# A change to a kernel

A Trainium2 kernel in Tile for eight cores. Each change is traced through the code before it is run; then its result is given, and at the end why.

## The inputs

From the reference program:

~~~python
kernel_name = 'mk_prb_d1_jaxref_r8_6bd542'
~~~

The reference program's inputs, by name, type and shape, before any split over the cores:

~~~text
L0_attn_x: bfloat16 [8, 512, 128]
L0_attn_delta: bfloat16 [128, 2, 1]
L0_attn_alpha: bfloat16 [128, 2, 1]
L0_attn_beta: bfloat16 [128, 2, 1]
L0_attn_gamma: bfloat16 [128, 2]
L0_attn_omega: bfloat16 [128]
L0_ffn_Wg: bfloat16 [4, 128, 4]
L0_ffn_bg: bfloat16 [4, 4]
L0_ffn_W1: bfloat16 [4, 128, 512]
L0_ffn_b1: bfloat16 [4, 512]
L0_ffn_W2: bfloat16 [4, 512, 128]
L0_ffn_b2: bfloat16 [4, 128]
~~~

## The kernel

This version passes the check below.

~~~python
from contextlib import ExitStack
import concourse.bass as bass
from concourse import mybir
from concourse.kernels.custom_comms.operand import get_peer_info
from concourse.libnrt import ArmIdentity
from concourse.masks import make_identity
BF = mybir.dt.bfloat16
F32 = mybir.dt.float32
ALU = mybir.AluOpType
ACTF = mybir.ActivationFunctionType
ENG = mybir.EngineType
P = 128
C = 4
E = 4
J = 4
R = 4
ORDER = (1, 2, 3, 0)
LASTE = ORDER[-1]
ARMS = 128
def input_shard_spec():
    return {"L0_attn_x": (("core_a", "core_b", "hbm"), None, None)}
def rank0_of(arm):
    base = arm.logical - arm.logical % 8
    for k in range(ARMS):
        a = ArmIdentity(k, n=ARMS)
        if a.logical == base:
            return a.pa
    raise AssertionError
def kernel(tc, ins, outs):
    nc = tc.nc
    out = outs[0]
    with ExitStack() as ctx:
        const = ctx.enter_context(tc.sbuf_pool(name="const", bufs=1))
        work = ctx.enter_context(tc.sbuf_pool(name="work", bufs=2))
        hpool = ctx.enter_context(tc.sbuf_pool(name="hpool", bufs=6))
        ps_h = ctx.enter_context(tc.psum_pool(name="ps_h", bufs=4))
        ps_y = ctx.enter_context(tc.psum_pool(name="ps_y", bufs=2))
        ps_c = ctx.enter_context(tc.psum_pool(name="ps_c", bufs=1))
        ps_m = ctx.enter_context(tc.psum_pool(name="ps_m", bufs=1))
        x_sb = const.tile([P, C, P], BF, name="x_sb")
        xin = ins["L0_attn_x"][0].rearrange("(p c) d -> p c d", c=C)
        w1 = const.tile([P, E, 512], BF, name="w1")
        w2 = const.tile([P, E, J, P], BF, name="w2")
        prm = const.tile([P, 9], BF, name="prm")
        b1 = const.tile([P, E, J], BF, name="b1")
        wg = const.tile([P, R, E], BF, name="wg")
        bgb = const.tile([P, R, E], BF, name="bgb")
        b2r = const.tile([P, P], BF, name="b2r")
        bd = const.tile([P, C, P], BF, name="bd")
        ident = const.tile([P, P], BF, name="ident")
        every = [const.tile([P, 7, 256], BF, name=f"every{h}") for h in range(2)]
        def load_w(e):
            nc.sync.dma_start(w1[:, e, :], ins["L0_ffn_W1"][e])
            nc.sync.dma_start(w2[:, e], ins["L0_ffn_W2"][e].rearrange("(p j) h -> p j h", j=J))
        nc.sync.dma_start(x_sb[:, 0:2, :], xin[:, 0:2, :])
        nc.sync.dma_start(x_sb[:, 2:4, :], xin[:, 2:4, :])
        load_w(ORDER[0])
        nc.sync.dma_start(b1[:], ins["L0_ffn_b1"].rearrange("e (p j) -> p e j", j=J))
        nc.sync.dma_start(wg[:], ins["L0_ffn_Wg"].rearrange("r h e -> h r e"))
        nc.sync.dma_start(bgb[:].rearrange("p r e -> p (r e)"), ins["L0_ffn_bg"].rearrange("(o r) e -> o (r e)", o=1).to_broadcast([P, R * E]))
        nc.sync.dma_start(prm[:, 0:2], ins["L0_attn_delta"].rearrange("d n o -> d (n o)"))
        nc.sync.dma_start(prm[:, 2:4], ins["L0_attn_alpha"].rearrange("d n o -> d (n o)"))
        load_w(ORDER[1])
        nc.sync.dma_start(prm[:, 4:6], ins["L0_attn_beta"].rearrange("d n o -> d (n o)"))
        nc.sync.dma_start(prm[:, 6:8], ins["L0_attn_gamma"][:, :])
        nc.sync.dma_start(prm[:, 8:9], ins["L0_attn_omega"].rearrange("(d o) -> d o", o=1))
        warm = const.tile([P, P], BF, name="warm")
        nc.vector.memset(warm[:], 0.0)
        eps = const.tile([P, 1], F32, name="eps")
        nc.vector.memset(eps[:], 1e-5)
        nc.vector.memset(b2r[:], 0.0)
        make_identity(nc, ident[:])
        nc.vector.memset(every[0][:], 0.0)
        nc.gpsimd.memset(every[1][:], 0.0)
        nc.gpsimd.memset(bd[:], 0.0)
        sel = const.tile([P, P], BF, name="sel")
        nc.gpsimd.memset(sel[:], 0.0)
        for g in range(4):
            nc.gpsimd.memset(sel[32 * g : 32 * g + 1, :], 1.0)
        cwpad = const.tile([P, C, 32], BF, name="cwpad")
        nc.gpsimd.memset(cwpad[:], 0.0)
        for g in range(4):
            nc.sync.dma_start(b2r[32 * g : 32 * g + E, :], ins["L0_ffn_b2"][:, :])
        load_w(ORDER[2])
        load_w(ORDER[3])
        cc = ctx.enter_context(tc.collective(replica_groups=[list(range(8))], shared_outs=[every[0][:], every[1][:]], sems=2))
        b1f = const.tile([P, E, J], F32, name="b1f")
        curbank = ps_c.tile([P, 512], F32, name="curbank")
        curps = [curbank[:, h * 256 : h * 256 + 256] for h in range(2)]
        base = const.tile([P, C, P], F32, name="base")
        xn = const.tile([P, C, P], BF, name="xn")
        q = const.tile([P, 2], F32, name="q")
        cf = const.tile([P, 3], F32, name="cf")
        diag = const.tile([P, 3, P], BF, name="diag")
        sc = const.tile([P, 2, 512], BF, name="sc")
        xt = const.tile([P, P, C], BF, name="xt")
        xt2 = xt[:].rearrange("h p c -> h (p c)")
        ms = tc.manual_schedule(engines={ENG.PE, ENG.Activation, ENG.DVE})
        ctx.enter_context(ms)
        wps = ps_m.tile([P, 4, P], F32, name="wps", tag="m")
        for i in range(9):
            nc.tensor.matmul(wps[:], warm[:], warm[:].rearrange("p (o m) -> p o m", o=1).to_broadcast([P, 4, P]), start=(i == 0), stop=(i == 8), skip_group_check=True)
        gdum = work.tile([P, 1], F32, name="gdum")
        nc.scalar.activation(gdum[:], eps[:], ACTF.Sqrt)
        st = work.tile([P, C, 6], F32, name="st")
        mv = work.tile([P, C, 2], F32, name="mv")
        rstd = work.tile([P, C], F32, name="rstd")
        for half in range(2):
            cs = (2 * half, 2 * half + 1)
            for c in cs:
                nc.vector.bn_stats(st[:, c, :], x_sb[:, c, :])
            for c in cs:
                nc.vector.bn_aggr(mv[:, c, :], st[:, c, :])
            nc.scalar.activation(rstd[:, cs[0] : cs[0] + 2], mv[:, cs[0] : cs[0] + 2, 1], ACTF.Sqrt, bias=eps[:])
        for half in range(2):
            cs = (2 * half, 2 * half + 1)
            nc.vector.reciprocal(rstd[:, cs[0] : cs[0] + 2], rstd[:, cs[0] : cs[0] + 2])
            for c in cs:
                nc.vector.tensor_scalar(xn[:, c, :], x_sb[:, c, :], mv[:, c, 0:1], rstd[:, c : c + 1], ALU.subtract, ALU.mult)
        nc.scalar.activation(gdum[:], eps[:], ACTF.Gelu_apprx_tanh)
        curT = None
        def new_cur():
            nonlocal curT
            curT = work.tile([P, 512], BF, name="curT")
        def tr(src_c, half, first=False):
            for i in range(2):
                nc.tensor.matmul(curps[half][:, i * P : (i + 1) * P], src_c(2 * half + i), ident[:], start=(first and half == 0 and i == 0), stop=True, skip_group_check=True)
        def copy_cur(half):
            nc.vector.tensor_copy(curT[:, half * 256 : half * 256 + 256], curps[half])
        new_cur()
        for half in range(2):
            tr(lambda c: xn[:, c, :], half, first=True)
            copy_cur(half)
            if half == 0:
                nc.vector.tensor_copy(b1f[:], b1[:])
        units = []
        for e in ORDER:
            if e in (ORDER[0], LASTE):
                for half in range(2):
                    for j in range(J):
                        units.append((e, j, half))
            else:
                for j in range(J):
                    units.append((e, j, None))
        NU = len(units)
        all_units = [(r,) + u for r in range(R) for u in units]
        hps = {}
        cur_of = {}
        ytile = {}
        cwt = {}
        def span(half):
            return (0, 512) if half is None else (half * 256, half * 256 + 256)
        def emit_w1(k):
            r, e, j, half = all_units[k]
            a, b = span(half)
            t = ps_h.tile([P, 512], F32, name="h_ps")
            nc.tensor.matmul(t[:, 0 : b - a], w1[:, e, j::J], curT[:, a:b], start=True, stop=True)
            hps[k] = t
        hmt = {}
        cwb = {}
        def emit_act(k):
            r, e, j, half = all_units[k]
            a, b = span(half)
            hm = hpool.tile([P, 512], BF, name="hm")
            nc.scalar.activation(hm[:, 0 : b - a], hps.pop(k)[:, 0 : b - a], ACTF.Gelu_apprx_tanh, bias=b1f[:, e, j : j + 1])
            hmt[k] = hm
        def emit_scale(k):
            r, e, j, half = all_units[k]
            sm = hpool.tile([P, 256], BF, name="sm")
            (nc.gpsimd if j < 2 else nc.vector).tensor_tensor(sm[:], hmt[k][:, 0:256], cwb[r][:, half * 256 : half * 256 + 256], ALU.mult)
            hmt[k] = sm
        def emit_w2(k):
            r, e, j, half = all_units[k]
            hm = hmt.pop(k)
            if e == LASTE and r < R - 1:
                nc.tensor.matmul(curps[half], w2[:, e, j, :], hm[:], start=False, stop=True, skip_group_check=True)
                return
            key = (r, e, half if e == LASTE else None)
            first = key not in ytile
            if first:
                ytile[key] = ps_y.tile([P, C, P], F32, name="y_ps")
            y = ytile[key]
            a, b = span(half)
            cs = range(a // P, b // P)
            for c in cs:
                yc = c - (2 * half if e == LASTE else 0)
                nc.tensor.matmul(y[:, yc, :], hm[:, c * P - a : c * P - a + P], w2[:, e, j, :], start=(first and c == cs[0]), stop=(j == J - 1), skip_group_check=True)
        lgps = {}
        def emit_logits(r, half):
            if half == 0:
                lgps[r] = ps_m.tile([P, C, E], F32, name="lg_ps", tag="m")
            for c in (2 * half, 2 * half + 1):
                nc.tensor.matmul(lgps[r][:, c, :], curT[:, c * P : (c + 1) * P], wg[:, r, :], start=(c == 0), stop=True, skip_group_check=True)
        gate = {}
        def emit_gate1(r):
            lg = work.tile([P, C, E], F32, name="lg")
            nc.vector.tensor_tensor(lg[:], lgps[r][:], bgb[:, r : r + 1, :].to_broadcast([P, C, E]), ALU.add)
            hi = work.tile([P, C, 2], F32, name="hi")
            lo = work.tile([P, C, 2], F32, name="lo")
            nc.vector.tensor_tensor(hi[:], lg[:, :, 0:2], lg[:, :, 2:4], ALU.max)
            nc.vector.tensor_tensor(lo[:], lg[:, :, 0:2], lg[:, :, 2:4], ALU.min)
            m = work.tile([P, C, 4], F32, name="m")
            nc.vector.tensor_tensor(m[:, :, 0], hi[:, :, 0], hi[:, :, 1], ALU.max)
            nc.vector.tensor_tensor(m[:, :, 1], hi[:, :, 0], hi[:, :, 1], ALU.min)
            nc.vector.tensor_tensor(m[:, :, 2], lo[:, :, 0], lo[:, :, 1], ALU.max)
            nc.vector.tensor_tensor(m[:, :, 1], m[:, :, 1], m[:, :, 2], ALU.max)
            nc.vector.tensor_tensor(m[:, :, 2], m[:, :, 0], m[:, :, 1], ALU.add)
            d = work.tile([P, C, E], F32, name="d")
            nc.vector.scalar_tensor_tensor(d[:], lg[:], 2.0, m[:, :, 2:3].to_broadcast([P, C, E]), ALU.mult, ALU.subtract)
            msk = work.tile([P, C, E], F32, name="msk")
            nc.vector.tensor_tensor(msk[:], lg[:], m[:, :, 1:2].to_broadcast([P, C, E]), ALU.is_ge)
            gate[r] = (d, msk)
        def emit_gate_act(r):
            d, msk = gate[r]
            t = work.tile([P, C, E], F32, name="t")
            nc.scalar.activation(t[:], d[:], ACTF.Tanh, scale=0.5)
            gate[r] = (t, msk)
        def emit_gate2(r):
            t, msk = gate[r]
            nc.vector.tensor_scalar(t[:], t[:], 0.5, 0.5, ALU.mult, ALU.add)
            cw = work.tile([P, C, E], F32, name="cw")
            nc.vector.tensor_tensor(cw[:], t[:], msk[:], ALU.mult)
            nc.vector.tensor_copy(cwpad[:, :, 0:E], cw[:])
            gate[r] = cw
        def emit_bd():
            ct = work.tile([P, C, 32], BF, name="ct")
            nc.vector.transpose(ct[:], cwpad[:])
            for g in range(4):
                gs = slice(32 * g, 32 * g + 32)
                nc.gpsimd.tensor_copy(bd[gs, :, gs], ct[gs, :, :])
        def emit_b2(half):
            nc.tensor.matmul(curps[half], b2r[:], bd[:, 2 * half : 2 * half + 2, :], start=False, stop=True, skip_group_check=True)
        def emit_cwb(r):
            t = ps_m.tile([P, 512], F32, name="cb_ps", tag="m")
            nc.tensor.matmul(t[:], sel[:], bd[:].rearrange("p c n -> p (c n)"), start=True, stop=True)
            s_ = work.tile([P, 512], BF, name="cwb")
            nc.vector.tensor_copy(s_[:], t[:])
            cwb[r] = s_
        bz = {}
        def emit_curtok(c):
            if c == 0:
                bz[0] = ps_m.tile([P, C, P], F32, name="bz", tag="m")
            nc.tensor.matmul(bz[0][:, c, :], curT[:, c * P : (c + 1) * P], ident[:], start=(c == 0), stop=False, skip_group_check=True)
        def emit_bz():
            for c in range(C):
                nc.tensor.matmul(bz[0][:, c, :], bd[:, c, :], b2r[:], start=False, stop=True, skip_group_check=True)
        prod = {}
        def emit_prod(r, e):
            y = ytile[(r, e, None)]
            pr = work.tile([P, C, P], BF, name=f"pr{e}")
            nc.vector.tensor_tensor(pr[:], y[:], gate[r][:, :, e : e + 1].to_broadcast([P, C, P]), ALU.mult)
            prod[(r, e)] = pr
        def emit_sum(r, c):
            e = ORDER[2]
            if c == 0:
                prod[(r, "t")] = work.tile([P, C, P], BF, name="s012")
            nc.vector.scalar_tensor_tensor(prod[(r, "t")][:, c, :], ytile[(r, e, None)][:, c, :], gate[r][:, c, e : e + 1], S01[r][:, c, :], ALU.mult, ALU.add)
        def emit_add(r, a, b, name):
            s = work.tile([P, C, P], BF, name=name)
            nc.vector.tensor_tensor(s[:], a[:], b[:], ALU.add)
            return s
        S01 = {}
        zt = {}
        def attn_params():
            th = work.tile([P, 4], F32, name="th")
            nc.scalar.activation(th[:], prm[:, 0:4], ACTF.Tanh, scale=0.5)
            sg = work.tile([P, 4], F32, name="sg")
            nc.gpsimd.tensor_scalar(sg[:], th[:], 0.5, 0.5, ALU.mult, ALU.add)
            nc.gpsimd.tensor_tensor(q[:], sg[:, 0:2], sg[:, 2:4], ALU.mult)
            nc.gpsimd.tensor_scalar(q[:], q[:], -1.0, 1.0, ALU.mult, ALU.add)
            nc.gpsimd.tensor_tensor(cf[:, 0:2], sg[:, 0:2], prm[:, 4:6], ALU.mult)
            nc.gpsimd.tensor_tensor(cf[:, 0:2], cf[:, 0:2], prm[:, 6:8], ALU.mult)
            nc.gpsimd.tensor_scalar(cf[:, 0:2], cf[:, 0:2], 0.5 * (0.5**0.5), None, ALU.mult)
            nc.gpsimd.tensor_scalar(cf[:, 2:3], prm[:, 8:9], 0.5, None, ALU.mult)
            for n in range(3):
                nc.gpsimd.tensor_scalar(diag[:, n, :], ident[:], cf[:, n : n + 1], None, ALU.mult)
        def attn_scan(n):
            nc.vector.tensor_tensor_scan(sc[:, n, :], q[:, n : n + 1].to_broadcast([P, 512]), xt2, 0.0, ALU.mult, ALU.add)
        def attn_pe(c):
            if c == 0:
                zt["z"] = ps_m.tile([P, C, P], F32, name="z_ps", tag="m")
            for n in range(3):
                src = xt2 if n == 2 else sc[:, n, :]
                nc.tensor.matmul(zt["z"][:, c, :], src[:, c::C], diag[:, n, :], start=(c == 0 and n == 0), stop=(n == 2), skip_group_check=True)
        def attn_act():
            tz = work.tile([P, C, P], F32, name="tz")
            nc.scalar.activation(tz[:], zt["z"][:], ACTF.Tanh)
            zt["t"] = tz
        def attn_dve():
            tz = zt["t"]
            nc.vector.scalar_tensor_tensor(tz[:], tz[:], 1.0, zt["z"][:], ALU.add, ALU.mult)
            nc.gpsimd.tensor_tensor(base[:], x_sb[:], tz[:], ALU.add)
        res = [const.tile([P, 2, P], BF, name=f"res{h}") for h in range(2)]
        def final_half(half):
            y = ytile[(R - 1, LASTE, half)]
            cw = gate[R - 1]
            for i in range(2):
                c = 2 * half + i
                nc.vector.scalar_tensor_tensor(res[half][:, i, :], y[:, i, :], cw[:, c, LASTE : LASTE + 1], base[:, c, :], ALU.mult, ALU.add)
        LA = 4
        emit_w1(0)
        nc.gpsimd.tensor_copy(xt[:, :, 0:2], curT[:, 0:256].rearrange("h (c p) -> h p c", c=2))
        emit_w1(1)
        emit_logits(0, 0)
        emit_w1(2)
        emit_w1(3)
        emit_logits(0, 1)
        nc.gpsimd.tensor_copy(xt[:, :, 2:4], curT[:, 256:512].rearrange("h (c p) -> h p c", c=2))
        emit_gate1(0)
        NT = len(all_units)
        for k in range(NT):
            r, e, j, half = all_units[k]
            i = k % NU
            last = r == R - 1
            emit_act(k)
            if r == 0 and i == 1:
                attn_params()
            if i == 8:
                emit_gate_act(r)
                emit_gate2(r)
            if r == 2 and i == 11:
                attn_act()
                attn_dve()
            if last or i < 16:
                emit_w2(k)
                if k + LA < NT:
                    emit_w1(k + LA)
            else:
                if i == 16:
                    emit_sum(r, 0)
                    emit_sum(r, 1)
                emit_scale(k)
                if i == 20:
                    new_cur()
                    emit_sum(r, 2)
                    copy_cur(0)
                    emit_sum(r, 3)
                emit_w1(k + LA)
                if i in (17, 21):
                    emit_b2(i // 21)
                if i in (18, 22):
                    s012 = prod[(r, "t")]
                    tr(lambda c: s012[:, c, :], i // 22)
                if i == 18:
                    emit_w2(k - 2)
                if i == 19:
                    for kk in range(k - 2, k + 1):
                        emit_w2(kk)
                if i == 23:
                    emit_logits(r + 1, 0)
                if i >= 20:
                    emit_w2(k)
                if i == 23:
                    copy_cur(1)
            if i == 0 and r > 0:
                emit_logits(r, 1)
                emit_gate1(r)
            if r == 2 and 4 <= i <= 7:
                attn_pe(i - 4)
            if last and 3 <= i <= 6:
                emit_curtok(i - 3)
            if r == 0 and i == 5:
                attn_scan(0)
            if r == 1 and i == 5:
                attn_scan(1)
            if i == 9:
                emit_bd()
                emit_prod(r, ORDER[0])
            if i == 11:
                emit_prod(r, ORDER[1])
                S01[r] = emit_add(r, prod[(r, ORDER[0])], prod[(r, ORDER[1])], "s01")
            if last:
                if i == 12:
                    emit_bz()
                    nc.vector.tensor_tensor(base[:], base[:], bz[0][:], ALU.add)
                    nc.vector.tensor_tensor(base[:], base[:], S01[r][:], ALU.add)
                if i == 15:
                    emit_prod(r, ORDER[2])
                    nc.vector.tensor_tensor(base[:], base[:], prod[(r, ORDER[2])][:], ALU.add)
                if i in (19, 23):
                    final_half(i // 23)
                continue
            if i == 11:
                emit_cwb(r)
        for arm in tc.SwitchCoreId([ENG.Pool], n=ARMS):
            rank = arm.logical % 8
            root = rank0_of(arm)
            if rank == 0:
                cc.wait_entry_barrier(synchronizes=[])
                for h in range(2):
                    cc.wait_inc(cc.sems[h], sum(bin(m).count("1") for m in masks_to(arm)), acquire=[every[h][:]])
            else:
                info = get_peer_info(arm.pa, root)
                for h in range(2):
                    cc.remote_dma(every[h][:, rank - 1, :], res[h][:].rearrange("p c h -> p (c h)"), remote_sem=cc.sems[h], pid=info.peer_pid, routing_id=info.peer_routing_id, dma_engine_mask=info.peer_dma_mask)
        outv = out.rearrange("b (p c) d -> p b (c d)", c=C)
        for h in range(2):
            cols = slice(h * 256, h * 256 + 256)
            nc.scalar.dma_start(outv[:, 0, cols], res[h][:].rearrange("p c h -> p (c h)"))
            nc.sync.dma_start(outv[:, 1:8, cols], every[h][:])
def masks_to(root_arm):
    res = []
    for k in range(ARMS):
        a = ArmIdentity(k, n=ARMS)
        if a.logical // 8 == root_arm.logical // 8 and a.logical % 8:
            res.append(get_peer_info(a.pa, root_arm.pa).peer_dma_mask)
    assert len(res) == 7
    return res
~~~

## The check

Each version is built for the chip and then run in the instruction-level simulator with its race detector on. The run must end, and the outputs must be finite and agree with the reference within bounds. A version can fail by a data race, a semaphore race, a deadlock, NaN or inf, wrong values, a read of memory that it has not written, or a refusal by the build. The simulator fills memory that was never written with NaN and refuses most reads of bytes that still belong to an earlier tile. Tile gives a tile its slot at its first write; tiles of one tag take their slots in the order in which the code first writes them, while other ready work may be reordered; a deadlock over slots is found when the kernel is built.

## Change 1, to the kernel above

~~~diff
--- before.py
+++ after.py
@@ -36,7 +36,6 @@
         ps_h = ctx.enter_context(tc.psum_pool(name="ps_h", bufs=4))
         ps_y = ctx.enter_context(tc.psum_pool(name="ps_y", bufs=2))
         ps_c = ctx.enter_context(tc.psum_pool(name="ps_c", bufs=1))
-        ps_m = ctx.enter_context(tc.psum_pool(name="ps_m", bufs=1))
         x_sb = const.tile([P, C, P], BF, name="x_sb")
         xin = ins["L0_attn_x"][0].rearrange("(p c) d -> p c d", c=C)
         w1 = const.tile([P, E, 512], BF, name="w1")
@@ -85,8 +84,8 @@
         load_w(ORDER[3])
         cc = ctx.enter_context(tc.collective(replica_groups=[list(range(8))], shared_outs=[every[0][:], every[1][:]], sems=2))
         b1f = const.tile([P, E, J], F32, name="b1f")
-        curbank = ps_c.tile([P, 512], F32, name="curbank")
-        curps = [curbank[:, h * 256 : h * 256 + 256] for h in range(2)]
+        curt = [ps_c.tile([P, 256], F32, name=f"curps{h}") for h in range(2)]
+        curps = [t[:] for t in curt]
         base = const.tile([P, C, P], F32, name="base")
         xn = const.tile([P, C, P], BF, name="xn")
         q = const.tile([P, 2], F32, name="q")
@@ -97,7 +96,7 @@
         xt2 = xt[:].rearrange("h p c -> h (p c)")
         ms = tc.manual_schedule(engines={ENG.PE, ENG.Activation, ENG.DVE})
         ctx.enter_context(ms)
-        wps = ps_m.tile([P, 4, P], F32, name="wps", tag="m")
+        wps = ps_y.tile([P, 4, P], F32, name="wps", tag="y")
         for i in range(9):
             nc.tensor.matmul(wps[:], warm[:], warm[:].rearrange("p (o m) -> p o m", o=1).to_broadcast([P, 4, P]), start=(i == 0), stop=(i == 8), skip_group_check=True)
         gdum = work.tile([P, 1], F32, name="gdum")
@@ -124,7 +123,7 @@
             curT = work.tile([P, 512], BF, name="curT")
         def tr(src_c, half, first=False):
             for i in range(2):
-                nc.tensor.matmul(curps[half][:, i * P : (i + 1) * P], src_c(2 * half + i), ident[:], start=(first and half == 0 and i == 0), stop=True, skip_group_check=True)
+                nc.tensor.matmul(curps[half][:, i * P : (i + 1) * P], src_c(2 * half + i), ident[:], start=(first and i == 0), stop=True, skip_group_check=True)
         def copy_cur(half):
             nc.vector.tensor_copy(curT[:, half * 256 : half * 256 + 256], curps[half])
         new_cur()
@@ -153,7 +152,7 @@
         def emit_w1(k):
             r, e, j, half = all_units[k]
             a, b = span(half)
-            t = ps_h.tile([P, 512], F32, name="h_ps")
+            t = ps_h.tile([P, 512], F32, name="h_ps", tag="h")
             nc.tensor.matmul(t[:, 0 : b - a], w1[:, e, j::J], curT[:, a:b], start=True, stop=True)
             hps[k] = t
         hmt = {}
@@ -167,7 +166,7 @@
         def emit_scale(k):
             r, e, j, half = all_units[k]
             sm = hpool.tile([P, 256], BF, name="sm")
-            (nc.gpsimd if j < 2 else nc.vector).tensor_tensor(sm[:], hmt[k][:, 0:256], cwb[r][:, half * 256 : half * 256 + 256], ALU.mult)
+            (nc.gpsimd if j == 0 else nc.vector).tensor_tensor(sm[:], hmt[k][:, 0:256], cwb[r][:, half * 256 : half * 256 + 256], ALU.mult)
             hmt[k] = sm
         def emit_w2(k):
             r, e, j, half = all_units[k]
@@ -178,7 +177,7 @@
             key = (r, e, half if e == LASTE else None)
             first = key not in ytile
             if first:
-                ytile[key] = ps_y.tile([P, C, P], F32, name="y_ps")
+                ytile[key] = ps_y.tile([P, C, P], F32, name="y_ps", tag="y")
             y = ytile[key]
             a, b = span(half)
             cs = range(a // P, b // P)
@@ -188,7 +187,7 @@
         lgps = {}
         def emit_logits(r, half):
             if half == 0:
-                lgps[r] = ps_m.tile([P, C, E], F32, name="lg_ps", tag="m")
+                lgps[r] = ps_y.tile([P, C, E], F32, name="lg_ps", tag="y")
             for c in (2 * half, 2 * half + 1):
                 nc.tensor.matmul(lgps[r][:, c, :], curT[:, c * P : (c + 1) * P], wg[:, r, :], start=(c == 0), stop=True, skip_group_check=True)
         gate = {}
@@ -231,7 +230,7 @@
         def emit_b2(half):
             nc.tensor.matmul(curps[half], b2r[:], bd[:, 2 * half : 2 * half + 2, :], start=False, stop=True, skip_group_check=True)
         def emit_cwb(r):
-            t = ps_m.tile([P, 512], F32, name="cb_ps", tag="m")
+            t = ps_y.tile([P, 512], F32, name="cb_ps", tag="y")
             nc.tensor.matmul(t[:], sel[:], bd[:].rearrange("p c n -> p (c n)"), start=True, stop=True)
             s_ = work.tile([P, 512], BF, name="cwb")
             nc.vector.tensor_copy(s_[:], t[:])
@@ -239,7 +238,7 @@
         bz = {}
         def emit_curtok(c):
             if c == 0:
-                bz[0] = ps_m.tile([P, C, P], F32, name="bz", tag="m")
+                bz[0] = ps_h.tile([P, C, P], F32, name="bz", tag="h")
             nc.tensor.matmul(bz[0][:, c, :], curT[:, c * P : (c + 1) * P], ident[:], start=(c == 0), stop=False, skip_group_check=True)
         def emit_bz():
             for c in range(C):
@@ -278,7 +277,7 @@
             nc.vector.tensor_tensor_scan(sc[:, n, :], q[:, n : n + 1].to_broadcast([P, 512]), xt2, 0.0, ALU.mult, ALU.add)
         def attn_pe(c):
             if c == 0:
-                zt["z"] = ps_m.tile([P, C, P], F32, name="z_ps", tag="m")
+                zt["z"] = ps_h.tile([P, C, P], F32, name="z_ps", tag="h")
             for n in range(3):
                 src = xt2 if n == 2 else sc[:, n, :]
                 nc.tensor.matmul(zt["z"][:, c, :], src[:, c::C], diag[:, n, :], start=(c == 0 and n == 0), stop=(n == 2), skip_group_check=True)
@@ -318,7 +317,7 @@
             if i == 8:
                 emit_gate_act(r)
                 emit_gate2(r)
-            if r == 2 and i == 11:
+            if r == 2 and i == 13:
                 attn_act()
                 attn_dve()
             if last or i < 16:
@@ -330,35 +329,43 @@
                     emit_sum(r, 0)
                     emit_sum(r, 1)
                 emit_scale(k)
-                if i == 20:
+                if i == 19:
+                    emit_sum(r, 2)
+                    emit_sum(r, 3)
                     new_cur()
-                    emit_sum(r, 2)
-                    copy_cur(0)
-                    emit_sum(r, 3)
-                emit_w1(k + LA)
-                if i in (17, 21):
-                    emit_b2(i // 21)
-                if i in (18, 22):
+                if i < 20:
+                    emit_w1(k + LA)
+                if i == 17:
+                    emit_b2(0)
+                    emit_b2(1)
+                if i == 18:
                     s012 = prod[(r, "t")]
-                    tr(lambda c: s012[:, c, :], i // 22)
-                if i == 18:
+                    tr(lambda c: s012[:, c, :], 0)
                     emit_w2(k - 2)
                 if i == 19:
                     for kk in range(k - 2, k + 1):
                         emit_w2(kk)
-                if i == 23:
-                    emit_logits(r + 1, 0)
-                if i >= 20:
+                    copy_cur(0)
+                if i == 20:
+                    emit_w2(k)
+                    emit_w1(k + LA)
+                    tr(lambda c: s012[:, c, :], 1)
+                if i == 21:
+                    emit_w2(k)
+                    emit_w1(k + LA)
+                if i >= 22:
                     emit_w2(k)
                 if i == 23:
                     copy_cur(1)
+                    emit_w1(k + LA - 1)
+                    emit_w1(k + LA)
+                    emit_logits(r + 1, 0)
             if i == 0 and r > 0:
                 emit_logits(r, 1)
                 emit_gate1(r)
-            if r == 2 and 4 <= i <= 7:
-                attn_pe(i - 4)
-            if last and 3 <= i <= 6:
-                emit_curtok(i - 3)
+            if r == 2 and i == 10:
+                for c in range(C):
+                    attn_pe(c)
             if r == 0 and i == 5:
                 attn_scan(0)
             if r == 1 and i == 5:
@@ -371,6 +378,8 @@
                 S01[r] = emit_add(r, prod[(r, ORDER[0])], prod[(r, ORDER[1])], "s01")
             if last:
                 if i == 12:
+                    for c in range(C):
+                        emit_curtok(c)
                     emit_bz()
                     nc.vector.tensor_tensor(base[:], base[:], bz[0][:], ALU.add)
                     nc.vector.tensor_tensor(base[:], base[:], S01[r][:], ALU.add)
@@ -380,7 +389,7 @@
                 if i in (19, 23):
                     final_half(i // 23)
                 continue
-            if i == 11:
+            if i == 13:
                 emit_cwb(r)
         for arm in tc.SwitchCoreId([ENG.Pool], n=ARMS):
             rank = arm.logical % 8
~~~

### Trace

1. Diff, in order.
 - Pools: `ps_m` (1 bank) goes away.
 - `curbank` (one bank, two column halves) becomes `curps0` and `curps1` in `ps_c`, one bank each.
 - `wps`: tag "y" of `ps_y` (2 slots).
 - `tr`: `start` is now set for i == 0 of both halves on the first call.
 - `h_ps`: explicit tag "h"; `y_ps`, `lg_ps`, `cb_ps`: tag "y"; `bz`, `z_ps`: tag "h" (4 slots).
 - `emit_scale`: GpSimd only for j == 0.
 - `attn_act`/`attn_dve`: i 11 to 13 in round 2.
 - Tail i = 16..23: `new_cur()` moves from i == 20 to i == 19; `emit_w1`, `emit_b2`, `tr`, `copy_cur`, `emit_logits` are re-placed.
 - `attn_pe`: all at i == 10; `emit_curtok`: all at i == 12; `emit_cwb`: i 11 to 13.

2. PSUM space. Banks are ps_h 4, ps_y 2, and ps_c with two differently named tiles, 2. That is 8 of 8. `[P, 256]` F32 is 1 KiB, padded to one bank. It fits exactly.

3. Does splitting the accumulator break the written bits? `tr(..., first=True)` on half 0 starts at i = 0, clearing bank curps0; i = 1 has no start, finds its bits clear and overwrites. Half 1 now does the same in its own bank. The Trainium skill's PSUM page says a first-flag matmul clears the whole 2 KiB bank in the quadrants written, so one start per bank is what the split needs. Later rounds call `tr` with first False and add. This agrees.

4. Tag "y", two slots. Prologue order: wps, lg(0). Round: y(1) at i = 0, y(2) at i = 8, y(3) at i = 12, cb at i = 13, lg(r+1) at i = 23.
 - y(1), round 0, takes the slot of wps, finished.
 - y(2) takes the slot of lg(r), read by `emit_gate1` no later than i = 0.
 - y(3) at 12 needs y(1): `emit_prod(r, ORDER[0])` at i = 9.
 - cb at 13 needs y(2): `emit_prod(r, ORDER[1])` at i = 11.
 - lg(r+1) at 23 and y(1) of the next round need y(3) and cb: `emit_sum` ends at i = 19, the cb copy at 13.
 - Round 3: y(0, half 0) at 16 follows y(2) freed at 11; y(0, half 1) at 20 follows y(3), read at 15.
 No cycle on these lines.

5. Tag "h", four slots. Can `z_ps` at r = 2, i = 10 block PE for ever? After `emit_w1(14)` (local index) the live tiles are h11..h14. z waits for h11, freed by act(11). That activation needs only w1(11), already earlier on PE, and an `hm` slot released by w2(5). So ACT goes on. w1(15) waits for act(12), w1(16) for act(13), w1(17) for act(14). ACT's order is act(13), tanh of z, act(14); tanh needs only the PE work at i = 10. z is freed by `attn_dve` at i = 13, ahead of the cb copy on DVE. No cycle. `bz` at round 3, i = 12 likewise waits for act(13) alone, whose matmul is earlier.

6. Engine legality. `emit_scale` on DVE takes two SBUF bf16 inputs, both starting at partition 0. `attn_dve` has one PSUM input. These operands are legal.

7. Tail, `w2` order. i = 18: `emit_w2(k - 2)` is unit 16. i = 19: units 17, 18, 19. i = 20..23: one each. All eight are issued once. `emit_b2(0)`, `emit_b2(1)` at 17 and `tr` halves at 18 and 20 also come once each. `copy_cur(0)` at 19 follows units 16..19, b2 and tr of half 0; `copy_cur(1)` at 23 follows its own. The sums for c = 2, 3 at i = 19 precede `tr(..., 1)` at 20, and `s012` stays bound from i = 18. The accumulator contents are complete at each copy.

8. Tail, `emit_w1`. Which `curT` does each call see? The code at i = 19 is `emit_scale(k)`, then `emit_sum(r, 2)`, `emit_sum(r, 3)`, `new_cur()`, and after that `if i < 20: emit_w1(k + LA)`.
 - i = 16..18: units 20..22, old `curT`, columns 256:512. Correct.
 - i = 19, k = 19, round 0: `emit_w1(23)`. all_units[23] is (0, 0, 3, 1), so a, b = 256, 512. The matmul is `w1[:, 0, 3::J]` against `curT[:, 256:512]`. `nonlocal curT` was rebound one statement earlier, so the operand is the new tile.
 - i = 20, 21: units 24, 25, half 0, after `copy_cur(0)`. Correct.
 - i = 23: units 26, 27, half 0. Correct.
 In the version before, `new_cur()` came at i == 20, so unit 23 at i = 19 read the old tile.

9. Does any line write columns 256:512 of the new tile before that matmul? `copy_cur(0)` at i = 19 comes after `emit_w1` and writes 0:256. `copy_cur(1)`, which writes 256:512, is emitted at i = 23. PE and DVE are in the manual schedule, and a read emitted before the write gets no dependency on it as a producer. Waiting for the later copy is also impossible in meaning: `copy_cur(1)` depends on `emit_w2(23)`, which depends on this matmul. So the read has no producer. In round 0 it is the second tile of the two `curT` slots, so that slot has never held a `curT`; its memory is unwritten, and at this read the tile has not had its first write, at which it would get a slot.

10. Remaining places. `emit_logits(r + 1, 0)` at 23 and `emit_logits(r, 1)` at i = 0 read columns already copied. `emit_cwb` at 13 precedes its first use at 16, and `bd` was built at 9. Nothing else fails here.

11. Ranking. The one fault found is certain on every schedule, in rounds 0, 1 and 2: unit 23's first-layer matmul reads half 1 of a tile no instruction has written. It is met in round 0, before any NaN could reach a later unit or an output. The forecast is a failure as a read of memory never written; a NaN that surfaces later, or a build refusal of the read, is the lesser chance.

Verdict before the run: it reads memory that it has not written, or goes out of bounds (chance of passing: 3 in 100).

### Result

The version read memory that it had not written, or went out of bounds.

~~~text
concourse.bass_interp.WorkerFailure: Worker process crashed during simulation: 1 (exit code 1), 2 (exit code 1), 3 (exit code 1), 4 (exit code 1), 5 (exit code 1), 6 (exit code 1), 7 (exit code 1), 8 (exit code 1)
Worker 1 raised RuntimeError: Attempt to read data for sbuf tensor curT_437 (id: 77) accessed memory that's uninitialized
(The other workers' errors are in this exception's `raised`, and on stderr.)
~~~

## Trying a fix

Steps 8 and 9 of the trace found this fault: worker 1's uninitialized SBUF tensor `curT_437` (id 77) is likely the rebound tile `emit_w1(23)` reads at columns 256:512. The repair must rebind `curT` after that call and before `copy_cur(0)`.

~~~diff
--- before.py
+++ after.py
@@ -333,5 +333,4 @@
                     emit_sum(r, 2)
                     emit_sum(r, 3)
-                    new_cur()
                 if i < 20:
                     emit_w1(k + LA)
@@ -346,4 +345,5 @@
                     for kk in range(k - 2, k + 1):
                         emit_w2(kk)
+                    new_cur()
                     copy_cur(0)
                 if i == 20:
~~~

Unit 23 now reads the old `curT`, whose two halves are written; units 24 to 27 read half 0 of the new one after its copy. No space is added: the third `curT` reuses a slot whose last readers come a round earlier. The eight PSUM banks and the slot orders of tags "y" and "h" show no cycle. The remaining risk is a race that the early stop hid, which weighs less than the closed read. Chance of passing: 89 in 100.

The patched version passed the check.

The run confirms that rebinding `curT` after unit 23's matmul is enough for the check; the patched version was not run on a chip. The patch cures the fault. `new_cur()` issues no instruction of its own, so the order of the instructions stays as the change wrote it, and no overlap or part of the change is given up. The slot and bank arguments were run together, none of them alone.

## Why change 1 failed

The rule is the check's own: most reads of memory never written are refused, and this matmul's is one of them. A helper that reads a `nonlocal` name takes whichever tile the name holds when it is called. Before the change, `new_cur()` stood at i == 20, after unit 23 had been issued, and that position protected the read.

A chip would be harmed too: by the code, unit 23's product would use whatever bytes the new slot held instead of the current activations, giving wrong values (not run).

The trace in hindsight. The forecast was right, and steps 8 and 9 decided it. The message confirms a `curT` tile with unwritten bytes; it names no instruction, and the run of the patched version supports the reading that unit 23's matmul was the reader.

Steps 7, 8 and 9 hold against the code.

Step 11 gave a build refusal the lesser chance; the result shows the build went through and the simulator stopped. The slot and bank reasoning of steps 2, 4 and 5 is supported by the patched version, which keeps those lines and passed.

To carry over. When a change moves a call that rebinds a shared tile name, list each helper that reads the name after the new position and check, for its exact columns, that a write into the new tile comes first.
